# A change to a kernel

A Trainium2 kernel in Tile for eight cores. Each change is traced through the code before it is run; then its result is given, and at the end why.

## The inputs

From the reference program:

~~~python
kernel_name = 'mk_hybrid_d1_jaxref_r8_28cec6'
~~~

The reference program's inputs, by name, type and shape, before any split over the cores:

~~~text
L0_attn_a_x: bfloat16 [4, 512, 256]
L0_attn_a_w_y: bfloat16 [256, 256]
L0_attn_a_b_y: bfloat16 [256]
L0_attn_a_w_x: bfloat16 [256, 256]
L0_attn_a_b_x: bfloat16 [256]
L0_attn_a_conv_w: bfloat16 [4, 256]
L0_attn_a_conv_b: bfloat16 [256]
L0_attn_a_a_param: bfloat16 [256]
L0_attn_a_w_ig: bfloat16 [256, 256]
L0_attn_a_b_ig: bfloat16 [256]
L0_attn_a_w_ag: bfloat16 [256, 256]
L0_attn_a_b_ag: bfloat16 [256]
L0_attn_a_w_out: bfloat16 [256, 256]
L0_attn_a_b_out: bfloat16 [256]
L0_attn_b_wq: bfloat16 [256, 256]
L0_attn_b_wk: bfloat16 [256, 256]
L0_attn_b_wv: bfloat16 [256, 256]
L0_attn_b_tau: bfloat16 [1]
L0_attn_b_nu: bfloat16 [1]
L0_ffn_gate_w: bfloat16 [16, 256]
L0_ffn_w1: bfloat16 [16, 256, 176]
L0_ffn_w2: bfloat16 [16, 176, 256]
L0_ffn_sw1: bfloat16 [1, 256, 176]
L0_ffn_sw2: bfloat16 [1, 176, 256]
~~~

## The kernel

This version passes the check below. Parts that the changes do not touch are left out, as marked.

~~~python
from concourse import mybir, bass
from concourse.libnrt import (
    PhysicalAddress,
    get_dma_mask_from_physical,
    logical_to_physical_core_id,
    TRN2_NUM_CORES_PER_NODE as NODE,
)
from concourse.masks import make_identity
ACT = mybir.ActivationFunctionType
ALU = mybir.AluOpType
AX = mybir.AxisListType
F32 = mybir.dt.float32
BF = mybir.dt.bfloat16
ALL = [list(range(8))]
EPS = 1e-5
def input_shard_spec():
    return {
        "L0_attn_a_x": (("core_a", "core_b"), "hbm", None),
        "L0_attn_b_wq": ("hbm", None),
        "L0_attn_b_wk": ("hbm", None),
        "L0_attn_b_wv": ("hbm", None),
    }
_PHYS = {}
def _phys(node_id):
    if node_id not in _PHYS:
        _PHYS[node_id] = [logical_to_physical_core_id(l, node_id, trn_type="TRN2") for l in range(NODE)]
    return _PHYS[node_id]
def arms(tc):
    for arm in tc.SwitchCoreId([mybir.EngineType.Pool], n=2 * NODE):
        phys = _phys(arm.node_id_4 & 1)
        l = phys.index(arm.pa.phys)
        first = l - l % 8
        yield l % 8, arm.pa.phys, phys[first:first + 8]
def mask_of(src, dst, n, taken=0):
    free = get_dma_mask_from_physical(src, dst) & ~taken
    es = [e for e in range(16) if free >> e & 1][:n]
    assert len(es) == n
    return sum(1 << e for e in es)
def transfer(out, in_, dst, mask, sem):
    pa = PhysicalAddress.from_phys(dst)
    return bass.RemoteDMATransfer(
        dma_engine_mask=mask,
        srcs=[in_],
        dsts=[bass.Dst(out, rid=pa.rid, pnc=pa.pnc, write_sem=sem)],
    )
def kernel(tc, ins, outs):
    nc = tc.nc
    A = lambda n: ins["L0_attn_a_" + n]
    B = lambda n: ins["L0_attn_b_" + n]
    Fn = lambda n: ins["L0_ffn_" + n]
    out = outs[0]
    V, S, G, T = nc.vector, nc.scalar, nc.gpsimd, nc.tensor
    import contextlib
    with contextlib.ExitStack() as es:
        cst = es.enter_context(tc.sbuf_pool(name="cst", bufs=1))
        wk_ = es.enter_context(tc.sbuf_pool(name="wrk", bufs=2))
        ET = mybir.EngineType
# ... lines 58 to 60 left out
        def one(k, name, dt=F32):
            return ps1.tile([128, 512 if dt == F32 else 1024], dt, tag="b%d" % k, name=name)
        def tl(shape, dt, name):
            return cst.tile(shape, dt, name=name)
        def big(name="big"):
            return ps.tile([128, 1024], F32, tag="big", name=name)
        def sm(name="sm"):
            return ps.tile([128, 512], F32, tag="sm", name=name)
        def smb(name="smb"):
            return ps.tile([128, 1024], BF, tag="sm", name=name)
        def accs(name="acc"):
            return [psa.tile([128, 512], F32, tag="acc%d" % b, name=name + str(b)) for b in range(2)]
        V_ = lambda ap: ap.rearrange("p (q c) -> p c q", c=2)
# ... lines 74 to 79 left out
        def ldvec(i, n):
            nc.sync.dma_start(out=vecs[:, i, :], in_=A(n)[:].rearrange("(p c) -> p c", c=2))
# ... lines 82 to 99 left out
        tn = tl([128, 2], BF, "tn")
# ... lines 101 to 104 left out
        wo = tl([128, 2, 256], BF, "wo")
# ... lines 106 to 115 left out
        for q in range(2):
            nc.sync.dma_start(out=w1[:, 8 * q:8 * q + 8], in_=w1d[8 * q:8 * q + 8].rearrange("e (p c) h -> p e c h", c=2))
        nc.sync.dma_start(out=w1[:, 16], in_=Fn("sw1")[0].rearrange("(p c) h -> p c h", c=2))
        w2 = tl([128, 24, 256], BF, "w2")
        w2d = Fn("w2")
        nc.sync.dma_start(out=w2[:, 22, :], in_=Fn("sw2")[0, 0:128, :])
        nc.sync.dma_start(out=w2[0:48, 23, :], in_=Fn("sw2")[0, 128:176, :])
        for g in range(4):
            for q in range(4):
                nc.sync.dma_start(out=w2[32 * q:32 * q + 32, 5 * g:5 * g + 5, :], in_=w2d[4 * g + q, 0:160, :].rearrange("(c r) d -> r c d", r=32))
        for q in range(8):
            nc.sync.dma_start(out=w2[16 * q:16 * q + 16, 20:22, :], in_=w2d[:, 160:176, :].rearrange("(i q) p d -> q p i d", q=8)[q])
        fin = [tl([128, 8, 256], BF, "fin%d" % b) for b in range(2)]
        for b in range(2):
            nc.sync.dma_start(out=fin[b][:], in_=A("x")[0].rearrange("(p b) d -> p b d", p=128)[:, b].unsqueeze(1).to_broadcast([128, 8, 256]))
        S.preload_act_table_set("natural_log_exp_and_others")
        wrm = tl([128, 512], BF, "wrm")
        V.memset(wrm[:], 0.0)
        hsrc = tl([128, 2], F32, "hsrc")
        V.memset(hsrc[:, 0:1], 1.0)
        V.memset(hsrc[:, 1:2], 0.0)
        epst = tl([128, 1], F32, "epst")
        V.memset(epst[:], EPS)
        one23 = tl([128, 1], F32, "one23")
        V.memset(one23[:], 1.0 + 2.0 ** -23)
        lnh = tl([128, 1], F32, "lnh")
        V.memset(lnh[:], float(-0.6931471805599453))
        tiny = tl([128, 1], F32, "tiny")
        V.memset(tiny[:], 2.0 ** -63)
        e8 = tl([128, 1], F32, "e8")
        V.memset(e8[:], 1e-8)
        z256 = tl([128, 256], F32, "z256")
        V.memset(z256[:], 0.0)
        hsnd = tl([128, 2, 2], F32, "hsnd")
        V.memset(hsnd[:, 1], 0.0)
        hal = tl([128, 2, 2, 3], BF, "hal")
        V.memset(hal[:, 1], 0.0)
        gs8 = tl([128, 2, 8], F32, "gs8")
        V.memset(gs8[:, :, 4:8], -9.0)
        ident = tl([128, 128], BF, "ident")
        make_identity(nc, ident[:])
        def warm(n, rhs=None, early=True):
            wps = one(1, "wps") if early else sm("wps")
            for _ in range(n):
                r = wrm[:] if rhs is None else rhs
                T.matmul(out=wps[:, 0:r.shape[1]], lhsT=wrm[:, 0:128], rhs=r, start=True, stop=True)
        warm(9)
        hm = tl([128, 1], F32, "hm")
        with tc.collective(replica_groups=ALL, shared_outs=[hm[:]], sems=1, alternate_barrier_sems=True) as cc:
            for r, me, chip in arms(tc):
                cc.remote_dma_fused([transfer(hm[:], hsrc[:, r % 2:r % 2 + 1], chip[r ^ 1], mask_of(me, chip[r ^ 1], 4), cc.sems[0].sem)])
            mrow = tl([5, 256], BF, "mrow")
            G.memset(mrow[:], 1.0)
            G.affine_select(out=mrow[:, 0:3], in_=mrow[:, 0:3], pattern=[[1, 3]], compare_op=ALU.is_ge, fill=0.0, base=-3, channel_multiplier=1)
            ones = tl([1, 128], BF, "ones")
            G.memset(ones[:], 1.0)
            cc.wait_inc(cc.sems[0], 4, acquire=[hm[:]])
        row = lambda x, b: x[b] if isinstance(x, list) else x[:, b, :]
        def stats2(xin, st, mv):
            for b in range(2):
                V.bn_stats(out=st[:, b, :], in_=row(xin, b))
            for b in range(2):
                V.bn_aggr(out=mv[:, b, :], in_=st[:, b, :])
        def stats(xin, b, st, mv):
            V.bn_stats(out=st[:, b, :], in_=xin[:, b, :])
            V.bn_aggr(out=mv[:, b, :], in_=st[:, b, :])
        def rstd(mv, rs, sl):
            S.activation(out=rs[:, sl], in_=mv[:, sl, 1], func=ACT.Ln, bias=epst[:])
            S.activation(out=rs[:, sl], in_=rs[:, sl], func=ACT.Exp, scale=-0.5)
        def center(xin, xn, mv, rs, b):
            V.tensor_scalar(out=xn[:, b, :], in0=row(xin, b), scalar1=mv[:, b, 0:1], scalar2=rs[:, b:b + 1], op0=ALU.subtract, op1=ALU.mult)
        def lnt():
            return (wk_.tile([128, 2, 6], F32, name="st"), wk_.tile([128, 2, 2], F32, name="mv"),
                    wk_.tile([128, 2], F32, name="rs"), wk_.tile([128, 2, 256], BF, name="xn"))
        def transpose_b(xn, pt, b):
            for c in range(2):
                T.transpose(out=pt[:, c * 256 + b * 128:c * 256 + (b + 1) * 128], in_=V_(xn[:, b, :])[:, c], identity=ident[:])
# ... lines 193 to 198 left out
        S.activation(out=spa[:], in_=ap_, func=ACT.Abs)
        S.activation(out=spa[:], in_=spa[:], func=ACT.Exp, scale=-1.0)
        S.activation(out=spa[:], in_=spa[:], func=ACT.Ln, bias=1.0)
        S.preload_act_table_set("gelu_and_others")
        wk = [tl([128, 2, 256], BF, "wk%d" % k) for k in range(4)]
        def wkk(k):
            V.tensor_tensor(out=wk[k][:], in0=wx[:], in1=cwb[:, k:k + 1, :].to_broadcast([128, 2, 256]), op=ALU.mult)
# ... lines 206 to 208 left out
        pt = one(0, "pt", BF)
        transpose_b(xn, pt, 1)
        transpose_b(xn, pt, 0)
        wkk(3)
        V.tensor_copy(out=hal[:, 0], in_=ptv(pt)[:, :, 1, 125:128])
        hin = tl([128, 2, 3], BF, "hin")
        with tc.collective(replica_groups=ALL, shared_outs=[hin[:]], sems=1, alternate_barrier_sems=True) as cc:
            for r, me, chip in arms(tc):
                cc.remote_dma_fused([transfer(hin[:], hal[:, r % 2], chip[r ^ 1], mask_of(me, chip[r ^ 1], 4), cc.sems[0].sem)])
            G.tensor_tensor(out=brow[0:4, :], in0=cw4[:], in1=bxb[:], op=ALU.mult)
            G.tensor_scalar(out=mrow[:, 0:3], in0=mrow[:, 0:3], scalar1=hm[0:5, 0:1], scalar2=None, op0=ALU.max)
            cc.wait_inc(cc.sems[0], 4, acquire=[hin[:]])
        tri = tl([128, 128], BF, "tri")
        G.memset(tri[:], 1.0)
        G.affine_select(out=tri[:], in_=tri[:], pattern=[[1, 128]], compare_op=ALU.is_ge, fill=0.0, base=0, channel_multiplier=-1)
        qkv = tl([128, 4, 24, 32], BF, "qkv")
        G.memset(qkv[:, :, :, 16:32], 0.0)
        G.memset(qkv[:, :, 8:16, 16:18], 1.0)
        G.memset(qkv[:, :, 16:24, 16], 1.0)
        SGN = lambda: G.tensor_scalar(out=qkv[:, :, 0:8, 16], in0=qkv[:, :, 8:16, 16], scalar1=sgn[:, 0:1], scalar2=None, op0=ALU.mult)
        cbx = tl([128, 2, 4, 32], BF, "cbx")
        G.memset(cbx[:], 0.0)
        w1p = tl([128, 2, 22, 128], BF, "w1p")
        def pack(copy, g, cs=(0, 1)):
            for c in cs:
                copy(out=w1p[:, c, 5 * g:5 * g + 5, :].rearrange("p k (q r) -> p k q r", r=32), in_=w1[:, 4 * g:4 * g + 4, c, 0:160].rearrange("p q (k r) -> p k q r", r=32))
        pack(G.tensor_copy, 0)
        pack(G.tensor_copy, 1)
        pack(G.tensor_copy, 2, (0,))
        py = [one(4 + m, "py%d" % m) for m in range(2)]
        pc = [one(2 + m, "pc%d" % m) for m in range(2)]
        def tap(m, k):
            for c in range(2):
                T.matmul(out=pc[m][:, 0:256], lhsT=V_(wk[k][:, c, :])[:, m], rhs=xT[c][:, k:k + 256], start=(k == 3 and c == 0), stop=False)
# ... lines 243 to 249 left out
        V.tensor_copy(out=byf[:], in_=vecs[:, 3, :])
# ... lines 251 to 262 left out
        hb = tl([128, 2, 2], F32, "hb")
        V.tensor_scalar(out=hb[:], in0=vecs[:, 1:3, :], scalar1=0.5, scalar2=None, op0=ALU.mult)
        V.tensor_scalar(out=spm[:], in0=ap_, scalar1=0.0, scalar2=None, op0=ALU.max)
        V.tensor_tensor(out=c2[:], in0=spa[:], in1=spm[:], op=ALU.add)
        V.tensor_scalar(out=c2[:], in0=c2[:], scalar1=-4.0, scalar2=None, op0=ALU.mult)
        cv = tl([128, 2, 256], BF, "cv")
        for m in range(2):
            for k in (2, 1, 0):
                tap(m, k)
            T.matmul(out=pc[m][:, 0:256], lhsT=V_(brow[:])[:, m], rhs=mrow[:], start=False, stop=True)
            if m == 0:
                tnf = tl([128, 2], F32, "tnf")
                ntau = tl([128, 1], F32, "ntau")
                V.tensor_copy(out=tnf[:], in_=tn[:])
                V.tensor_scalar(out=ntau[:], in0=tnf[:, 0:1], scalar1=-1.0, scalar2=None, op0=ALU.mult)
                V.tensor_tensor(out=ntau[:], in0=ntau[:], in1=tnf[:, 0:1], op=ALU.min)
                sgn = tl([128, 1], F32, "sgn")
                V.tensor_scalar(out=sgn[:], in0=tnf[:, 0:1], scalar1=0.0, scalar2=None, op0=ALU.is_ge)
                V.tensor_scalar(out=sgn[:], in0=sgn[:], scalar1=-2.0, scalar2=1.0, op0=ALU.mult, op1=ALU.add)
                wide = tl([1, 1], mybir.dt.int32, "wide")
                V.tensor_scalar(out=wide[:], in0=ntau[0:1, :], scalar1=-32.0, scalar2=None, op0=ALU.is_lt)
            V.tensor_copy(out=cv[:, m], in_=pc[m][:, 0:256])
        _, wv = nc.values_load_multi_w_load_instructions(wide[0:1, 0:1], min_val=0, max_val=1, skip_runtime_bounds_check_because="the DVE wrote a comparison")
        wv = wv[0]
        th = tl([128, 2, 256], F32, "th")
        tx = tl([128, 2, 256], F32, "tx")
        pa = [[one(0, "pa00"), one(4, "pa01")], [one(5, "pa10"), one(6, "pa11")]]
        def gate(g, m):
            w = (wag, wig)[g]
            for c in range(2):
                T.matmul(out=pa[g][m][:, 0:256], lhsT=V_(w[:, c, :])[:, m], rhs=cv[:, c, :], start=c == 0, stop=c == 1)
        SGN()
        warm(3, wk[0][:, 0, :])
        a = tl([128, 2, 256], F32, "a")
        a2 = tl([128, 2, 256], F32, "a2")
        mu = tl([128, 2, 256], F32, "mu")
        nx = tl([128, 2, 256], F32, "nx")
        hh = tl([128, 2, 256], F32, "hh")
        ca = tl([128, 2, 256], F32, "ca")
        hy = tl([128, 2, 256], BF, "hy")
        cy = tl([128, 2, 256], BF, "cy")
        for m in range(2):
            gate(0, m)
            S.activation(out=th[:, m, :], in_=pa[0][m][:, 0:256], func=ACT.Tanh, bias=hb[:, 0, m:m + 1], scale=0.5)
        for m in range(2):
            S.activation(out=a[:, m, :], in_=th[:, m, :], func=ACT.Exp, bias=c2[:, m:m + 1], scale=c2[:, m:m + 1])
            V.scalar_tensor_tensor(out=a2[:, m, 0:1], in0=a[:, m, 0:1], scalar=hm[:, 0:1], in1=a[:, m, 0:1], op0=ALU.mult, op1=ALU.mult)
            V.tensor_tensor(out=a2[:, m, 1:256], in0=a[:, m, 1:256], in1=a[:, m, 1:256], op=ALU.mult)
        for m in range(2):
            gate(1, m)
            S.activation(out=tx[:, m, :], in_=pa[1][m][:, 0:256], func=ACT.Tanh, bias=hb[:, 1, m:m + 1], scale=0.5)
            V.scalar_tensor_tensor(out=nx[:, m], in0=tx[:, m], scalar=1.0, in1=cv[:, m], op0=ALU.add, op1=ALU.mult)
        S.preload_act_table_set("natural_log_exp_and_others")
        for m in range(2):
            V.tensor_tensor_scan(out=ca[:, m, :], data0=a[:, m, :], data1=z256[:], initial=1.0, op0=ALU.mult, op1=ALU.add)
        V.tensor_tensor(out=cy[:], in0=ca[:], in1=yg[:], op=ALU.mult)
        for m in range(2):
            S.activation(out=mu[:, m], in_=a2[:, m], func=ACT.Ln, bias=one23[:], scale=-1.0)
            S.activation(out=mu[:, m], in_=mu[:, m], func=ACT.Exp, scale=0.5, bias=lnh[:])
            V.tensor_tensor(out=nx[:, m], in0=nx[:, m], in1=mu[:, m], op=ALU.mult)
            V.tensor_tensor_scan(out=hh[:, m, :], data0=a[:, m, :], data1=nx[:, m, :], initial=0.0, op0=ALU.mult, op1=ALU.add)
        V.tensor_copy(out=hsnd[:, 0], in_=hh[:, :, 255])
        h0 = tl([128, 2], F32, "h0")
        with tc.collective(replica_groups=ALL, shared_outs=[h0[:]], sems=1, alternate_barrier_sems=True) as cc:
            for r, me, chip in arms(tc):
                cc.remote_dma_fused([transfer(h0[:], hsnd[:, r % 2], chip[r ^ 1], mask_of(me, chip[r ^ 1], 4), cc.sems[0].sem)])
            cc.wait_inc(cc.sems[0], 4, acquire=[h0[:]])
        V.tensor_tensor(out=hy[:, 0], in0=hh[:, 0], in1=yg[:, 0], op=ALU.mult)
        V.tensor_tensor(out=hy[:, 1], in0=hh[:, 1], in1=yg[:, 1], op=ALU.mult)
        wo2 = tl([128, 2, 256], BF, "wo2")
        for c in range(2):
            V.tensor_scalar(out=wo2[:, c, :], in0=wo[:, c, :], scalar1=h0[:, c:c + 1], scalar2=None, op0=ALU.mult)
        gwT = tl([128, 2, 16], BF, "gwT")
        wT = tl([128, 2, 384], BF, "wT")
        pg = one(2, "pg", BF)
        for c in range(2):
            T.transpose(out=pg[:, c * 16:(c + 1) * 16], in_=V_(gw[:])[:, c], identity=ident[0:16, 0:16])
        pw = one(7, "pw", BF)
        for i in range(3):
            for c in range(2):
                T.transpose(out=pw[:, c * 384 + i * 128:c * 384 + (i + 1) * 128], in_=V_(wqkv[:, i, :])[:, c], identity=ident[:])
        warm(23)
        S.copy(out=gwT[:], in_=pg[:, 0:32].rearrange("p (c e) -> p c e", c=2))
        S.copy(out=wT[:], in_=pw[:, 0:768].rearrange("p (c e) -> p c e", c=2))
        for c in range(2):
            S.copy(out=w1p[:, c, 20:22, :].rearrange("p k (q r) -> p (k q) r", r=16), in_=w1[:, 0:16, c, 160:176])
        pack(S.copy, 2, (1,))
        pack(S.copy, 3)
        x1 = tl([128, 2, 256], F32, "x1")
        es1.close()
        psa = es.enter_context(tc.psum_pool(name="psa", bufs=1))
        es2 = es.enter_context(contextlib.ExitStack())
        ps = es2.enter_context(tc.psum_pool(name="ps", bufs=2))
        po = accs("po")
        for b in range(2):
            o = po[b][:, 0:256]
            T.matmul(out=o, lhsT=ones[:], rhs=bo[:], start=True, stop=False)
            T.matmul(out=o, lhsT=ident[:], rhs=x0[:, b, :], start=False, stop=False)
            for c in range(2):
                T.matmul(out=o, lhsT=hy[:, c, b * 128:(b + 1) * 128], rhs=wo[:, c, :], start=False, stop=False)
        for b in range(2):
            for c in range(2):
                T.matmul(out=po[b][:, 0:256], lhsT=cy[:, c, b * 128:(b + 1) * 128], rhs=wo2[:, c, :], start=False, stop=c == 1)
        warm(14, cy[:, 0, :], False)
        ln = lnt()
        pov = [po[b][:, 0:256] for b in range(2)]
        stats2(pov, ln[0], ln[1])
        MASKS = [[i] * 32 for i in range(4)] + [[4 + 2 * i] * 16 + [5 + 2 * i] * 16 for i in range(2)]
        ORD = [23, 22] + list(range(22))
        def w1chunk(ch, c):
            if ch < 22:
                return w1p[:, c, ch, :]
            return w1[:, 16, c, 0:128] if ch == 22 else w1[:, 16, c, 128:176]
        cbt = tl([128, 6, 256], BF, "cbt")
        hid = tl([128, 24, 256], BF, "hid")
        def moe(xin, ln, emit, idle=lambda: None, post=lambda b: None, lull=(0, 0)):
            st, mv, rs, xn = ln
            rstd(mv, rs, slice(0, 2))
            S.preload_act_table_set("silu_and_others")
            center(xin, xn, mv, rs, 0)
            center(xin, xn, mv, rs, 1)
            xt = wk_.tile([128, 2, 256], BF, name="xt")
            for b in range(2):
                pt = smb("pt")
                transpose_b(xn, pt, b)
                if b == 0:
                    warm(lull[0], xn[:, 0, :], False)
                V.tensor_copy(out=xt[:, :, b * 128:(b + 1) * 128], in_=ptv(pt)[:, :, b])
            warm(lull[1], xn[:, 0, :], False)
            pg = sm("pgate")
# ... lines 393 to 395 left out
            s = wk_.tile([128, 2, 16], F32, name="s")
            S.activation(out=s[:], in_=pg[:, 0:32].rearrange("p (b e) -> p b e", b=2), func=ACT.Tanh, scale=0.5)
            idle()
            def up(q):
                pw = big("pw1")
                for j in range(4):
                    ch = ORD[q * 4 + j]
                    n = 48 if ch == 23 else 128
                    for c in range(2):
                        T.matmul(out=pw[0:n, j * 256:(j + 1) * 256], lhsT=w1chunk(ch, c), rhs=xt[:, c, :], start=c == 0, stop=c == 1)
                if q > 0:
                    S.activation(out=hid[:, q * 4:q * 4 + 4, :], in_=pw[:].rearrange("p (j t) -> p j t", j=4), func=ACT.Silu)
                else:
                    S.activation(out=hid[0:48, 0, :], in_=pw[0:48, 0:256], func=ACT.Silu)
                    S.activation(out=hid[:, 1:4, :], in_=pw[:, 256:1024].rearrange("p (j t) -> p j t", j=3), func=ACT.Silu)
            sv = s[:].rearrange("p b (g i j) -> p (b g) i j", i=2, j=2)
            mx = wk_.tile([128, 8, 2], F32, name="mx")
            sp = wk_.tile([128, 8, 2], F32, name="sp")
            t1 = wk_.tile([128, 8], F32, name="t1")
            t2 = wk_.tile([128, 8], F32, name="t2")
            tp = wk_.tile([128, 2, 16], F32, name="tp")
            g8 = wk_.tile([128, 2, 8], F32, name="g8")
            m8 = wk_.tile([128, 2, 8], F32, name="m8")
            dn = wk_.tile([128, 2], F32, name="dn")
            cbm = wk_.tile([128, 2, 16], F32, name="cbm")
# ... lines 421 to 436 left out
            V.reciprocal(out=dn[:], in_=dn[:])
            dnb = lambda n: dn[:].unsqueeze(2).unsqueeze(3).to_broadcast([128, 2, 4, n])
            V.tensor_tensor(out=cbx[:, :, :, 0:4], in0=cbm[:].rearrange("p b (i q) -> p b q i", q=4), in1=dnb(4), op=ALU.mult)
            for i in range(2):
# ... lines 441 to 444 left out
            for b in range(2):
                T.transpose(out=pct[:, b * 128:(b + 1) * 128], in_=cbx[:, b].rearrange("p q s -> p (q s)"), identity=ident[:])
            ct = wk_.tile([128, 256], BF, name="ct")
            V.tensor_copy(out=ct[:], in_=pct[:, 0:256])
            ac = accs("ac")
            def down(ks, b):
                for k in ks:
                    ch = ORD[k]
                    n = 48 if ch == 23 else 128
                    T.matmul(out=ac[b][:, 0:256], lhsT=hid[0:n, k, b * 128:(b + 1) * 128], rhs=w2[0:n, ch, :], start=k == 0, stop=k == 23)
            def weigh(lo, hi, n):
                for k in range(lo, hi):
                    V.stream_shuffle(out=cbt[:, k, :].bitcast(F32), in_=ct[:].bitcast(F32), mask=MASKS[k])
                w = cbt[:, lo:hi, :] if n == hi - lo else cbt[:, lo:hi, :].to_broadcast([128, n, 256])
                h = hid[:, 2 + 5 * lo:2 + 5 * lo + n, :]
                V.tensor_tensor(out=h, in0=h, in1=w, op=ALU.mult)
            up(4)
            down([0, 1], 0)
            down([0, 1], 1)
            up(5)
            S.preload_act_table_set("natural_log_exp_and_others")
# ... lines 466 to 468 left out
            for g in range(2):
                for b in range(2):
                    down(range(2 + 5 * g, 7 + 5 * g), b)
            down(range(12, 24), 0)
            emit(0, ac[0][:, 0:256])
            down(range(12, 24), 1)
            post(0)
            emit(1, ac[1][:, 0:256])
            post(1)
        x2 = tl([128, 2, 256], F32, "x2")
        l2 = lnt()
        def emit1(b, p):
            V.tensor_tensor(out=x2[:, b, :], in0=p, in1=x1[:, b, :], op=ALU.add)
            stats(x2, b, l2[0], l2[1])
            rstd(l2[1], l2[2], slice(b, b + 1))
            center(x2, l2[3], l2[1], l2[2], b)
        def keep():
            for b in range(2):
                S.copy(out=x1[:, b, :], in_=pov[b])
        xa = []
        def post1(b):
            pt = smb("pt3")
            transpose_b(l2[3], pt, b)
            xt3 = tl([128, 2, 128], BF, "xt3%d" % b)
            S.copy(out=xt3[:], in_=ptv(pt)[:, :, b])
            x_ = tl([128, 2, 2, 128], BF, "xa%d" % b)
            xa.append(x_)
            with tc.collective(replica_groups=ALL, shared_outs=[x_[:]], sems=1, alternate_barrier_sems=True) as cc:
                for r, me, chip in arms(tc):
                    m1 = mask_of(me, chip[r ^ 1], 8)
                    m2 = mask_of(me, me, 8, m1)
                    cc.remote_dma_fused([transfer(x_[:, r % 2], xt3[:], chip[r ^ 1], m1, cc.sems[0].sem),
                                         transfer(x_[:, r % 2], xt3[:], me, m2, cc.sems[0].sem)])
                cc.wait_inc(cc.sems[0], 16, acquire=[x_[:]])
        moe(pov, ln, emit1, keep, post1)
        qkT = tl([128, 4, 512], BF, "qkT")
        pqs, sss = [], []
        pvr = accs("pvr")[0]
        for b in range(2):
            pq = big("pq")
            for hf in range(2):
                for c in range(2):
                    T.matmul(out=pq[:, hf * 512:hf * 512 + 256], lhsT=xa[b][:, hf, c, :], rhs=wT[:, c, 0:256], start=c == 0, stop=c == 1)
            pqs.append(pq[:].rearrange("p (t x) -> p t x", t=2)[:, :, 0:256])
            sss.append(wk_.tile([128, 2, 16], F32, name="ss"))
        for b in range(2):
            for hf in range(2):
                for c in range(2):
                    T.matmul(out=pvr[:, (2 * hf + b) * 128:(2 * hf + b) * 128 + 128], lhsT=xa[b][:, hf, c, :], rhs=wT[:, c, 256:384], start=c == 0, stop=c == 1)
        def invnorm(ss, mid=None, *m):
            S.activation(out=ss, in_=ss, func=ACT.Ln, bias=tiny[:])
            S.activation(out=ss, in_=ss, func=ACT.Exp, scale=0.5)
            if mid is not None:
                mid(*m)
            S.activation(out=ss, in_=ss, func=ACT.Ln, bias=e8[:])
            S.activation(out=ss, in_=ss, func=ACT.Exp, scale=-1.0)
        def square(b):
            sq = wk_.tile([128, 2, 256], F32, name="sq")
            S.activation(out=sq[:], in_=pqs[b], func=ACT.Square)
            V.tensor_reduce(out=sss[b][:].rearrange("p t h -> p (t h)"), in_=sq[:].rearrange("p t (h d) -> p (t h) d", d=16), axis=AX.X, op=ALU.add)
        def scale_qk(b):
            V.tensor_tensor(out=qkv[:, b:4:2, 0:16, 0:16], in0=pqs[b].rearrange("p t (h d) -> p t h d", d=16), in1=sss[b][:].unsqueeze(3).to_broadcast([128, 2, 16, 16]), op=ALU.mult)
        def flip(b):
            qT_ = qkT[:].rearrange("p g (t b x) -> p t g b x", t=2, b=2)
            for i, z in enumerate("qk"):
                pt = smb("pt" + z) if b == 0 else ps.tile([128, 2048], BF, tag="big", name="pt" + z)
                for t in range(2):
                    for g in range(2):
                        T.transpose(out=pt[:, (2 * t + g) * 128:(2 * t + g + 1) * 128], in_=qkv[:, 2 * t + b, (2 * i + g) * 4:(2 * i + g + 1) * 4, :].rearrange("p h d -> p (h d)"), identity=ident[:])
                o, n = qT_[:, :, 2 * i:2 * i + 2, b], pt[:, 0:512].rearrange("p (t g x) -> p t g x", t=2, g=2)
                if i == 0:
                    V.tensor_scalar(out=o, in0=n, scalar1=tnf[:, 0:1], scalar2=None, op0=ALU.mult)
                else:
                    S.copy(out=o, in_=n)
        vsq = tl([128, 32, 16], F32, "vsq")
        vss = tl([128, 32], F32, "vss")
        vr = pvr[:, 0:512].rearrange("p (h d) -> p h d", d=16)
        def scale_v():
            V.tensor_scalar(out=vss[:], in0=vss[:], scalar1=1e-8, scalar2=None, op0=ALU.add)
            V.reciprocal(out=vss[:], in_=vss[:])
            V.tensor_scalar(out=vss[:], in0=vss[:], scalar1=tnf[:, 1:2], scalar2=None, op0=ALU.mult)
            V.tensor_tensor(out=qkv[:, :, 16:24, 0:16], in0=pvr[:, 0:512].rearrange("p (t h d) -> p t h d", t=4, d=16), in1=vss[:].rearrange("p (t h) -> p t h", t=4).unsqueeze(3).to_broadcast([128, 4, 8, 16]), op=ALU.mult)
        square(0)
        invnorm(sss[0][:], square, 1)
        scale_qk(0)
        invnorm(sss[1][:])
        S.activation(out=vsq[:], in_=vr, func=ACT.Square)
        scale_qk(1)
        for b in range(2):
            flip(b)
        V.tensor_reduce(out=vss[:], in_=vsq[:], axis=AX.X, op=ALU.add)
        ms = tl([128, 512], F32, "ms")
        mx = tl([128, 4, 8], F32, "mx")
        with tc.If(wv > 0):
            for tb in range(4):
                n = (tb + 1) * 128
# ... lines 565 to 580 left out
        OFF = [0, 512, 1024, 896]
        pT = tl([128, 8, 1280], BF, "pT")
        att = tl([128, 2, 4, 64], BF, "att")
        rec = tl([128, 4, 8], F32, "rec")
        atr = [tl([128, 2, 2, 64], BF, "atr%d" % g) for g in range(2)]
        x3 = tl([128, 2, 256], F32, "x3")
        def scores(hd, kb, o):
            g, j = hd // 4, hd % 4
            T.matmul(out=o, lhsT=qkT[32 * j:32 * j + 32, 2 + g, kb * 128:(kb + 1) * 128], rhs=qkT[32 * j:32 * j + 32, g, kb * 128:512], start=True, stop=True)
        def probs(s):
            sl = 4 * (s % 2) + 2 * (s // 2)
            A, B_ = sl, sl + 1
# ... lines 593 to 620 left out
        def pvmm(s):
            for t in range(2):
                sl, hd = 4 * (s % 2) + 2 * (s // 2) + t, 4 * (s // 2) + 2 * (s % 2) + t
                for qb in range(4):
                    for kb in range(qb + 1):
                        o = OFF[kb] + (qb - kb) * 128
                        T.matmul(out=pv[qb // 2][:, (qb % 2) * 256 + hd * 32:(qb % 2) * 256 + hd * 32 + 17], lhsT=pT[:, sl, o:o + 128], rhs=qkv[:, kb, 16 + hd, 0:17], start=kb == 0, stop=kb == qb)
        l3 = lnt()
        def send(g):
            pvv = [pv[i][:].rearrange("p (q h d) -> p q h d", q=2, d=32)[:, :, 4 * g:4 * g + 4] for i in range(2)]
            rr = [rec[:, 2 * i:2 * i + 2, 4 * g:4 * g + 4] for i in range(2)]
            for i in range(2):
                V.reciprocal(out=rr[i], in_=pvv[i][:, :, :, 16])
            for i in range(2):
                V.tensor_tensor(out=att[:, g, 2 * i:2 * i + 2].rearrange("p q (h d) -> p q h d", d=16), in0=pvv[i][:, :, :, 0:16], in1=rr[i].unsqueeze(3).to_broadcast([128, 2, 4, 16]), op=ALU.mult)
            with tc.collective(replica_groups=ALL, shared_outs=[atr[g][:]], sems=1, alternate_barrier_sems=True) as cc:
                for r, me, chip in arms(tc):
                    p = r % 2
                    m1 = mask_of(me, chip[r ^ 1], 8)
                    m2 = mask_of(me, me, 8, m1)
                    cc.remote_dma_fused([transfer(atr[g][:, p], att[:, g, 2 * (1 - p):2 * (1 - p) + 2], chip[r ^ 1], m1, cc.sems[0].sem),
                                         transfer(atr[g][:, p], att[:, g, 2 * p:2 * p + 2], me, m2, cc.sems[0].sem)])
                cc.wait_inc(cc.sems[0], 16, acquire=[atr[g][:]])
        st3 = tl([128, 2, 2, 6], F32, "st3")
        def add3(g, b):
            V.tensor_tensor(out=x3[:, b, :].rearrange("p (s c) -> p s c", s=2)[:, :, 64 * g:64 * g + 64], in0=x2[:, b, :].rearrange("p (s c) -> p s c", s=2)[:, :, 64 * g:64 * g + 64],
                            in1=atr[g][:, :, b, :], op=ALU.add)
        def stat3(g, b):
            V.bn_stats(out=st3[:, b, g, :], in_=x3[:, b, :].rearrange("p (s c) -> p s c", s=2)[:, :, 64 * g:64 * g + 64])
# ... lines 650 to 652 left out
        bk = lambda: ps3.tile([128, 512], F32, tag="sb", name="sb")[:]
# ... lines 654 to 664 left out
        stat3(0, 0)
        stat3(0, 1)
        pvmm(3)
        send(1)
        es3.close()
        ps = es.enter_context(tc.psum_pool(name="ps4", bufs=2))
        warm(15, att[:, 1].rearrange("p q c -> p (q c)"), False)
        for b in range(2):
            add3(1, b)
        for b in range(2):
            stat3(1, b)
        for b in range(2):
            V.bn_aggr(out=l3[1][:, b, :], in_=st3[:, b])
        yo = [tl([128, 256], BF, "yo%d" % b) for b in range(2)]
        def emit2(b, p):
            V.tensor_tensor(out=yo[b][:], in0=p, in1=x3[:, b, :], op=ALU.add)
        moe(x3, l3, emit2, lull=(0, 3))
        ov = out[:, :, :].rearrange("b t d -> (b t) d").rearrange("(r k p) d -> p r k d", p=128, k=2)
        with tc.collective(replica_groups=ALL, shared_outs=[fin[0][:], fin[1][:]], sems=2, alternate_barrier_sems=True) as cc:
            for b in range(2):
                for r, me, chip in arms(tc):
                    cc.remote_dma_fused([transfer(fin[b][:, r], yo[b][:], chip[0], mask_of(me, chip[0], 16 if r < 4 else 8), cc.sems[b].sem)])
                for r, me, chip in arms(tc):
                    if r == 0:
                        cc.wait_inc(cc.sems[b], 96, acquire=[fin[b][:]])
                with tc.If(pid == 0):
                    nc.sync.dma_start(out=ov[:, :, b], in_=fin[b][:])
~~~

## The check

Each version is built for the chip and then run in the instruction-level simulator with its race detector on. The run must end, and the outputs must be finite and agree with the reference within bounds. A version can fail by a data race, a semaphore race, a deadlock, NaN or inf, wrong values, a read of memory that it has not written, or a refusal by the build. The simulator fills memory that was never written with NaN and refuses most reads of bytes that still belong to an earlier tile. Tile gives a tile its slot at its first write; tiles of one tag take their slots in the order in which the code first writes them, while other ready work may be reordered; a deadlock over slots is found when the kernel is built. The race detector takes semaphore waits and drains, with what follows from them, as order. Queue order serves between TensorE's matmuls and transposes, except in the row-tile case below; on another engine it does not order a compute instruction's write after an earlier compute instruction's read, whatever the distance. It also counts as data races, when nothing orders them, two engines on one PSUM bank and 32-partition quadrant, reads included; two matmuls from different row tiles of one tiling mode into one bank and quadrant; and two Pool instructions in which different Q7 cores both read or both write the same 16 partitions, the cores being counted from each operand's start partition. A wait on an engine's compute instruction covers its earlier compute instructions. Most reads of SBUF or PSUM bytes last written under another tensor's name are refused, padding included.

## Change 1, to the kernel above

~~~diff
--- before.py
+++ after.py
@@ -125,9 +125,10 @@
                 nc.sync.dma_start(out=w2[32 * q:32 * q + 32, 5 * g:5 * g + 5, :], in_=w2d[4 * g + q, 0:160, :].rearrange("(c r) d -> r c d", r=32))
         for q in range(8):
             nc.sync.dma_start(out=w2[16 * q:16 * q + 16, 20:22, :], in_=w2d[:, 160:176, :].rearrange("(i q) p d -> q p i d", q=8)[q])
-        fin = [tl([128, 8, 256], BF, "fin%d" % b) for b in range(2)]
-        for b in range(2):
-            nc.sync.dma_start(out=fin[b][:], in_=A("x")[0].rearrange("(p b) d -> p b d", p=128)[:, b].unsqueeze(1).to_broadcast([128, 8, 256]))
+        fin = [tl([128, 8, 256], BF, "fin0")] + [tl([128, 8, 128], BF, "fin%d" % i) for i in (1, 2)]
+        for i in range(3):
+            n = 128 if i else 256
+            nc.sync.dma_start(out=fin[i][:], in_=A("x")[0].rearrange("(p b) d -> p b d", p=128)[:, 0, 0:n].unsqueeze(1).to_broadcast([128, 8, n]))
         S.preload_act_table_set("natural_log_exp_and_others")
         wrm = tl([128, 512], BF, "wrm")
         V.memset(wrm[:], 0.0)
@@ -142,8 +143,6 @@
         V.memset(lnh[:], float(-0.6931471805599453))
         tiny = tl([128, 1], F32, "tiny")
         V.memset(tiny[:], 2.0 ** -63)
-        e8 = tl([128, 1], F32, "e8")
-        V.memset(e8[:], 1e-8)
         z256 = tl([128, 256], F32, "z256")
         V.memset(z256[:], 0.0)
         hsnd = tl([128, 2, 2], F32, "hsnd")
@@ -152,6 +151,10 @@
         V.memset(hal[:, 1], 0.0)
         gs8 = tl([128, 2, 8], F32, "gs8")
         V.memset(gs8[:, :, 4:8], -9.0)
+        lne8 = tl([128, 1], F32, "lne8")
+        V.memset(lne8[:], -18.420680743952367)
+        cen = tl([128, 2, 128], BF, "cen")
+        V.memset(cen[:, 1], -1.0 / 256)
         ident = tl([128, 128], BF, "ident")
         make_identity(nc, ident[:])
         def warm(n, rhs=None, early=True):
@@ -221,6 +224,7 @@
         tri = tl([128, 128], BF, "tri")
         G.memset(tri[:], 1.0)
         G.affine_select(out=tri[:], in_=tri[:], pattern=[[1, 128]], compare_op=ALU.is_ge, fill=0.0, base=0, channel_multiplier=-1)
+        G.tensor_scalar(out=cen[:, 0], in0=ident[:], scalar1=-1.0 / 256, scalar2=None, op0=ALU.add)
         qkv = tl([128, 4, 24, 32], BF, "qkv")
         G.memset(qkv[:, :, :, 16:32], 0.0)
         G.memset(qkv[:, :, 8:16, 16:18], 1.0)
@@ -270,29 +274,28 @@
             for k in (2, 1, 0):
                 tap(m, k)
             T.matmul(out=pc[m][:, 0:256], lhsT=V_(brow[:])[:, m], rhs=mrow[:], start=False, stop=True)
-            if m == 0:
-                tnf = tl([128, 2], F32, "tnf")
-                ntau = tl([128, 1], F32, "ntau")
-                V.tensor_copy(out=tnf[:], in_=tn[:])
-                V.tensor_scalar(out=ntau[:], in0=tnf[:, 0:1], scalar1=-1.0, scalar2=None, op0=ALU.mult)
-                V.tensor_tensor(out=ntau[:], in0=ntau[:], in1=tnf[:, 0:1], op=ALU.min)
-                sgn = tl([128, 1], F32, "sgn")
-                V.tensor_scalar(out=sgn[:], in0=tnf[:, 0:1], scalar1=0.0, scalar2=None, op0=ALU.is_ge)
-                V.tensor_scalar(out=sgn[:], in0=sgn[:], scalar1=-2.0, scalar2=1.0, op0=ALU.mult, op1=ALU.add)
-                wide = tl([1, 1], mybir.dt.int32, "wide")
-                V.tensor_scalar(out=wide[:], in0=ntau[0:1, :], scalar1=-32.0, scalar2=None, op0=ALU.is_lt)
             V.tensor_copy(out=cv[:, m], in_=pc[m][:, 0:256])
-        _, wv = nc.values_load_multi_w_load_instructions(wide[0:1, 0:1], min_val=0, max_val=1, skip_runtime_bounds_check_because="the DVE wrote a comparison")
-        wv = wv[0]
+        tnf = tl([128, 2], F32, "tnf")
+        ntau = tl([128, 1], F32, "ntau")
+        V.tensor_copy(out=tnf[:], in_=tn[:])
+        V.tensor_scalar(out=ntau[:], in0=tnf[:, 0:1], scalar1=-1.0, scalar2=None, op0=ALU.mult)
+        V.tensor_tensor(out=ntau[:], in0=ntau[:], in1=tnf[:, 0:1], op=ALU.min)
+        sgn = tl([128, 1], F32, "sgn")
+        V.tensor_scalar(out=sgn[:], in0=tnf[:, 0:1], scalar1=0.0, scalar2=None, op0=ALU.is_ge)
+        V.tensor_scalar(out=sgn[:], in0=sgn[:], scalar1=-2.0, scalar2=1.0, op0=ALU.mult, op1=ALU.add)
+        wide = tl([1, 1], mybir.dt.int32, "wide")
+        V.tensor_scalar(out=wide[:], in0=ntau[0:1, :], scalar1=-32.0, scalar2=None, op0=ALU.is_lt)
         th = tl([128, 2, 256], F32, "th")
         tx = tl([128, 2, 256], F32, "tx")
         pa = [[one(0, "pa00"), one(4, "pa01")], [one(5, "pa10"), one(6, "pa11")]]
-        def gate(g, m):
+        def gate(g, m, cs):
             w = (wag, wig)[g]
-            for c in range(2):
+            for c in cs:
                 T.matmul(out=pa[g][m][:, 0:256], lhsT=V_(w[:, c, :])[:, m], rhs=cv[:, c, :], start=c == 0, stop=c == 1)
         SGN()
-        warm(3, wk[0][:, 0, :])
+        for g in range(2):
+            for m in range(2):
+                gate(g, m, (0,))
         a = tl([128, 2, 256], F32, "a")
         a2 = tl([128, 2, 256], F32, "a2")
         mu = tl([128, 2, 256], F32, "mu")
@@ -302,16 +305,18 @@
         hy = tl([128, 2, 256], BF, "hy")
         cy = tl([128, 2, 256], BF, "cy")
         for m in range(2):
-            gate(0, m)
+            gate(0, m, (1,))
             S.activation(out=th[:, m, :], in_=pa[0][m][:, 0:256], func=ACT.Tanh, bias=hb[:, 0, m:m + 1], scale=0.5)
         for m in range(2):
             S.activation(out=a[:, m, :], in_=th[:, m, :], func=ACT.Exp, bias=c2[:, m:m + 1], scale=c2[:, m:m + 1])
             V.scalar_tensor_tensor(out=a2[:, m, 0:1], in0=a[:, m, 0:1], scalar=hm[:, 0:1], in1=a[:, m, 0:1], op0=ALU.mult, op1=ALU.mult)
             V.tensor_tensor(out=a2[:, m, 1:256], in0=a[:, m, 1:256], in1=a[:, m, 1:256], op=ALU.mult)
         for m in range(2):
-            gate(1, m)
+            gate(1, m, (1,))
             S.activation(out=tx[:, m, :], in_=pa[1][m][:, 0:256], func=ACT.Tanh, bias=hb[:, 1, m:m + 1], scale=0.5)
             V.scalar_tensor_tensor(out=nx[:, m], in0=tx[:, m], scalar=1.0, in1=cv[:, m], op0=ALU.add, op1=ALU.mult)
+        _, wv = nc.values_load_multi_w_load_instructions(wide[0:1, 0:1], min_val=0, max_val=1, skip_runtime_bounds_check_because="the DVE wrote a comparison")
+        wv = wv[0]
         S.preload_act_table_set("natural_log_exp_and_others")
         for m in range(2):
             V.tensor_tensor_scan(out=ca[:, m, :], data0=a[:, m, :], data1=z256[:], initial=1.0, op0=ALU.mult, op1=ALU.add)
@@ -329,6 +334,7 @@
             cc.wait_inc(cc.sems[0], 4, acquire=[h0[:]])
         V.tensor_tensor(out=hy[:, 0], in0=hh[:, 0], in1=yg[:, 0], op=ALU.mult)
         V.tensor_tensor(out=hy[:, 1], in0=hh[:, 1], in1=yg[:, 1], op=ALU.mult)
+        pack(G.tensor_copy, 3)
         wo2 = tl([128, 2, 256], BF, "wo2")
         for c in range(2):
             V.tensor_scalar(out=wo2[:, c, :], in0=wo[:, c, :], scalar1=h0[:, c:c + 1], scalar2=None, op0=ALU.mult)
@@ -341,13 +347,19 @@
         for i in range(3):
             for c in range(2):
                 T.transpose(out=pw[:, c * 384 + i * 128:c * 384 + (i + 1) * 128], in_=V_(wqkv[:, i, :])[:, c], identity=ident[:])
-        warm(23)
+        warm(19)
         S.copy(out=gwT[:], in_=pg[:, 0:32].rearrange("p (c e) -> p c e", c=2))
-        S.copy(out=wT[:], in_=pw[:, 0:768].rearrange("p (c e) -> p c e", c=2))
+        wTa = tl([128, 2, 384], BF, "wTa")
+        S.copy(out=wTa[:], in_=pw[:, 0:768].rearrange("p (c e) -> p c e", c=2))
+        pcen = [one(3, "pcen0"), one(5, "pcen1")]
+        for c in range(2):
+            for k in range(2):
+                T.matmul(out=pcen[c][:, 0:384], lhsT=cen[:, (c + k) % 2], rhs=wTa[:, k, :], start=k == 0, stop=k == 1)
         for c in range(2):
             S.copy(out=w1p[:, c, 20:22, :].rearrange("p k (q r) -> p (k q) r", r=16), in_=w1[:, 0:16, c, 160:176])
         pack(S.copy, 2, (1,))
-        pack(S.copy, 3)
+        for c in range(2):
+            S.copy(out=wT[:, c, :], in_=pcen[c][:, 0:384])
         x1 = tl([128, 2, 256], F32, "x1")
         es1.close()
         psa = es.enter_context(tc.psum_pool(name="psa", bufs=1))
@@ -358,8 +370,9 @@
             o = po[b][:, 0:256]
             T.matmul(out=o, lhsT=ones[:], rhs=bo[:], start=True, stop=False)
             T.matmul(out=o, lhsT=ident[:], rhs=x0[:, b, :], start=False, stop=False)
-            for c in range(2):
-                T.matmul(out=o, lhsT=hy[:, c, b * 128:(b + 1) * 128], rhs=wo[:, c, :], start=False, stop=False)
+        for c in range(2):
+            for b in range(2):
+                T.matmul(out=po[b][:, 0:256], lhsT=hy[:, c, b * 128:(b + 1) * 128], rhs=wo[:, c, :], start=False, stop=False)
         for b in range(2):
             for c in range(2):
                 T.matmul(out=po[b][:, 0:256], lhsT=cy[:, c, b * 128:(b + 1) * 128], rhs=wo2[:, c, :], start=False, stop=c == 1)
@@ -375,7 +388,7 @@
             return w1[:, 16, c, 0:128] if ch == 22 else w1[:, 16, c, 128:176]
         cbt = tl([128, 6, 256], BF, "cbt")
         hid = tl([128, 24, 256], BF, "hid")
-        def moe(xin, ln, emit, idle=lambda: None, post=lambda b: None, lull=(0, 0)):
+        def moe(xin, ln, emit, idle=lambda: None, post=lambda b: None, lull=(0, 0), split=False):
             st, mv, rs, xn = ln
             rstd(mv, rs, slice(0, 2))
             S.preload_act_table_set("silu_and_others")
@@ -447,11 +460,16 @@
             ct = wk_.tile([128, 256], BF, name="ct")
             V.tensor_copy(out=ct[:], in_=pct[:, 0:256])
             ac = accs("ac")
-            def down(ks, b):
+            parts = [[(ac[0], 0, 256)], [(ac[1], 0, 256)]]
+            if split:
+                parts[1] = [(ac[1], 0, 128), (sm("ac2"), 128, 256)]
+            def down(ks, b, which=None):
                 for k in ks:
                     ch = ORD[k]
                     n = 48 if ch == 23 else 128
-                    T.matmul(out=ac[b][:, 0:256], lhsT=hid[0:n, k, b * 128:(b + 1) * 128], rhs=w2[0:n, ch, :], start=k == 0, stop=k == 23)
+                    for i, (t, lo, hi) in enumerate(parts[b]):
+                        if which in (None, i):
+                            T.matmul(out=t[:, 0:hi - lo], lhsT=hid[0:n, k, b * 128:(b + 1) * 128], rhs=w2[0:n, ch, lo:hi], start=k == 0, stop=k == 23)
             def weigh(lo, hi, n):
                 for k in range(lo, hi):
                     V.stream_shuffle(out=cbt[:, k, :].bitcast(F32), in_=ct[:].bitcast(F32), mask=MASKS[k])
@@ -471,24 +489,34 @@
                     down(range(2 + 5 * g, 7 + 5 * g), b)
             down(range(12, 24), 0)
             emit(0, ac[0][:, 0:256])
-            down(range(12, 24), 1)
-            post(0)
-            emit(1, ac[1][:, 0:256])
-            post(1)
+            if split:
+                for i, (t, lo, hi) in enumerate(parts[1]):
+                    down(range(12, 24), 1, i)
+                    emit(1 + i, t[:, 0:hi - lo])
+            else:
+                down(range(12, 18), 1)
+                post(0)
+                down(range(18, 24), 1)
+                emit(1, ac[1][:, 0:256])
+                post(1)
         x2 = tl([128, 2, 256], F32, "x2")
+        x2b = tl([128, 2, 256], BF, "x2b")
         l2 = lnt()
+        psum2 = []
+        def full2(b):
+            V.tensor_tensor(out=x2[:, b, :], in0=psum2[b], in1=x1[:, b, :], op=ALU.add)
+            stats(x2, b, l2[0], l2[1])
         def emit1(b, p):
-            V.tensor_tensor(out=x2[:, b, :], in0=p, in1=x1[:, b, :], op=ALU.add)
-            stats(x2, b, l2[0], l2[1])
-            rstd(l2[1], l2[2], slice(b, b + 1))
-            center(x2, l2[3], l2[1], l2[2], b)
+            psum2.append(p)
+            V.tensor_tensor(out=x2b[:, b, :], in0=p, in1=x1[:, b, :], op=ALU.add)
+            full2(b)
         def keep():
             for b in range(2):
                 S.copy(out=x1[:, b, :], in_=pov[b])
         xa = []
         def post1(b):
             pt = smb("pt3")
-            transpose_b(l2[3], pt, b)
+            transpose_b(x2b, pt, b)
             xt3 = tl([128, 2, 128], BF, "xt3%d" % b)
             S.copy(out=xt3[:], in_=ptv(pt)[:, :, b])
             x_ = tl([128, 2, 2, 128], BF, "xa%d" % b)
@@ -501,6 +529,17 @@
                                          transfer(x_[:, r % 2], xt3[:], me, m2, cc.sems[0].sem)])
                 cc.wait_inc(cc.sems[0], 16, acquire=[x_[:]])
         moe(pov, ln, emit1, keep, post1)
+        sd = tl([128, 2], F32, "sd")
+        S.activation(out=sd[:], in_=l2[1][:, :, 1], func=ACT.Ln, bias=epst[:])
+        S.activation(out=sd[:], in_=sd[:], func=ACT.Exp, scale=0.5, bias=lne8[:])
+        e8s = tl([128, 2, 2], F32, "e8s")
+        with tc.collective(replica_groups=ALL, shared_outs=[e8s[:]], sems=1, alternate_barrier_sems=True) as cc:
+            for r, me, chip in arms(tc):
+                m1 = mask_of(me, chip[r ^ 1], 4)
+                m2 = mask_of(me, me, 4, m1)
+                cc.remote_dma_fused([transfer(e8s[:, r % 2], sd[:], chip[r ^ 1], m1, cc.sems[0].sem),
+                                     transfer(e8s[:, r % 2], sd[:], me, m2, cc.sems[0].sem)])
+            cc.wait_inc(cc.sems[0], 8, acquire=[e8s[:]])
         qkT = tl([128, 4, 512], BF, "qkT")
         pqs, sss = [], []
         pvr = accs("pvr")[0]
@@ -515,13 +554,15 @@
             for hf in range(2):
                 for c in range(2):
                     T.matmul(out=pvr[:, (2 * hf + b) * 128:(2 * hf + b) * 128 + 128], lhsT=xa[b][:, hf, c, :], rhs=wT[:, c, 256:384], start=c == 0, stop=c == 1)
-        def invnorm(ss, mid=None, *m):
-            S.activation(out=ss, in_=ss, func=ACT.Ln, bias=tiny[:])
-            S.activation(out=ss, in_=ss, func=ACT.Exp, scale=0.5)
+        def invnorm(b, mid=None, *m):
+            ss = sss[b]
+            S.activation(out=ss[:], in_=ss[:], func=ACT.Ln, bias=tiny[:])
+            S.activation(out=ss[:], in_=ss[:], func=ACT.Exp, scale=0.5)
             if mid is not None:
                 mid(*m)
-            S.activation(out=ss, in_=ss, func=ACT.Ln, bias=e8[:])
-            S.activation(out=ss, in_=ss, func=ACT.Exp, scale=-1.0)
+            for t in range(2):
+                S.activation(out=ss[:, t], in_=ss[:, t], func=ACT.Ln, bias=e8s[:, t, b:b + 1])
+            S.activation(out=ss[:], in_=ss[:], func=ACT.Exp, scale=-1.0)
         def square(b):
             sq = wk_.tile([128, 2, 256], F32, name="sq")
             S.activation(out=sq[:], in_=pqs[b], func=ACT.Square)
@@ -544,14 +585,14 @@
         vss = tl([128, 32], F32, "vss")
         vr = pvr[:, 0:512].rearrange("p (h d) -> p h d", d=16)
         def scale_v():
-            V.tensor_scalar(out=vss[:], in0=vss[:], scalar1=1e-8, scalar2=None, op0=ALU.add)
+            V.tensor_tensor(out=vss[:].rearrange("p (t h) -> p t h", t=4), in0=vss[:].rearrange("p (t h) -> p t h", t=4), in1=e8s[:].rearrange("p t b -> p (t b)").unsqueeze(2).to_broadcast([128, 4, 8]), op=ALU.add)
             V.reciprocal(out=vss[:], in_=vss[:])
             V.tensor_scalar(out=vss[:], in0=vss[:], scalar1=tnf[:, 1:2], scalar2=None, op0=ALU.mult)
             V.tensor_tensor(out=qkv[:, :, 16:24, 0:16], in0=pvr[:, 0:512].rearrange("p (t h d) -> p t h d", t=4, d=16), in1=vss[:].rearrange("p (t h) -> p t h", t=4).unsqueeze(3).to_broadcast([128, 4, 8, 16]), op=ALU.mult)
         square(0)
-        invnorm(sss[0][:], square, 1)
+        invnorm(0, square, 1)
         scale_qk(0)
-        invnorm(sss[1][:])
+        invnorm(1)
         S.activation(out=vsq[:], in_=vr, func=ACT.Square)
         scale_qk(1)
         for b in range(2):
@@ -665,27 +706,32 @@
         stat3(0, 0)
         stat3(0, 1)
         pvmm(3)
+        for wps in [bk()]:
+            for _ in range(2):
+                T.matmul(out=wps, lhsT=wrm[:, 0:128], rhs=wrm[:], start=True, stop=True)
         send(1)
         es3.close()
         ps = es.enter_context(tc.psum_pool(name="ps4", bufs=2))
-        warm(15, att[:, 1].rearrange("p q c -> p (q c)"), False)
+        warm(16, att[:, 1].rearrange("p q c -> p (q c)"), False)
         for b in range(2):
             add3(1, b)
         for b in range(2):
             stat3(1, b)
         for b in range(2):
             V.bn_aggr(out=l3[1][:, b, :], in_=st3[:, b])
-        yo = [tl([128, 256], BF, "yo%d" % b) for b in range(2)]
-        def emit2(b, p):
-            V.tensor_tensor(out=yo[b][:], in0=p, in1=x3[:, b, :], op=ALU.add)
-        moe(x3, l3, emit2, lull=(0, 3))
+        COL = [(0, 0, 256), (1, 0, 128), (1, 128, 256)]
+        yo = [tl([128, hi - lo], BF, "yo%d" % i) for i, (b, lo, hi) in enumerate(COL)]
+        def emit2(i, p):
+            b, lo, hi = COL[i]
+            V.tensor_tensor(out=yo[i][:], in0=p, in1=x3[:, b, lo:hi], op=ALU.add)
+        moe(x3, l3, emit2, lull=(0, 3), split=True)
         ov = out[:, :, :].rearrange("b t d -> (b t) d").rearrange("(r k p) d -> p r k d", p=128, k=2)
-        with tc.collective(replica_groups=ALL, shared_outs=[fin[0][:], fin[1][:]], sems=2, alternate_barrier_sems=True) as cc:
-            for b in range(2):
+        with tc.collective(replica_groups=ALL, shared_outs=[f[:] for f in fin], sems=3, alternate_barrier_sems=True) as cc:
+            for i, (b, lo, hi) in enumerate(COL):
                 for r, me, chip in arms(tc):
-                    cc.remote_dma_fused([transfer(fin[b][:, r], yo[b][:], chip[0], mask_of(me, chip[0], 16 if r < 4 else 8), cc.sems[b].sem)])
+                    cc.remote_dma_fused([transfer(fin[i][:, r], yo[i][:], chip[0], mask_of(me, chip[0], 16 if r < 4 else 8), cc.sems[i].sem)])
                 for r, me, chip in arms(tc):
                     if r == 0:
-                        cc.wait_inc(cc.sems[b], 96, acquire=[fin[b][:]])
+                        cc.wait_inc(cc.sems[i], 96, acquire=[fin[i][:]])
                 with tc.If(pid == 0):
-                    nc.sync.dma_start(out=ov[:, :, b], in_=fin[b][:])
+                    nc.sync.dma_start(out=ov[:, :, b, lo:hi], in_=fin[i][:])
~~~

### Trace

1. The hunks, in order.
 - `fin`: two [128,8,256] tiles become fin0 [128,8,256] and fin1, fin2 [128,8,128], each preloaded by DMA from `A("x")`.
 - `e8` goes; `lne8` [128,1] and `cen` [128,2,128] BF come; Pool writes `cen[:, 0]`.
 - The `tnf`/`ntau`/`sgn`/`wide` block leaves the `m == 0` branch; the register load of `wide` moves behind the gates.
 - `gate` takes `cs`; c=0 is issued for all four `pa` tiles (b0, b4, b5, b6), c=1 later; `warm(3)` goes.
 - `pack(…, 3)` moves from ScalarE to Pool, after the h0 collective.
 - `wTa` takes the old `wT` copy; `pcen` (tags b3, b5) takes centred weights; `wT` comes from there.
 - The `hy` matmuls are reordered.
 - `moe` gains `split`: `ac2` (tag sm), `parts`, `which`.
 - The first moe's post is placed between downs; `x2b` replaces `l2[3]`.
 - A new collective fills `e8s` from `sd`; `invnorm` and `scale_v` use it.
 - Two warm matmuls go into an `sb` tile; three `yo` tiles and sems=3 at the end.

2. fin preload. The source is `[:, 0, 0:n]`, [128,n], unsqueezed to [128,8,n]; the destination is [128,8,n]. For i=0 n=256, for i=1,2 n=128. Shapes agree, and the bytes per partition total 4096+2048+2048 = 8192, as before.

3. `cen`. VectorE writes `cen[:, 1]` with -1/256; Pool writes `cen[:, 0]` as ident - 1/256. Are the values exact in bf16? 1-2^-8 needs eight significant bits, which bf16 holds, and -2^-8 is a power of two. Pool touches SBUF only, from partition 0 over all 128, so each Q7 core keeps its own partitions. Both halves are written before the `pcen` matmuls, and those reads are tracked through the tile.

4. `tnf` block. `SGN()` reads `sgn` as a closure variable; the assignment now stands after the loop and still before `SGN()`. `wide` is written by `op0=ALU.is_lt` before the load; `wv` is assigned before `tc.If(wv > 0)`. Nothing printed between the old and new load positions uses `wv`. Closed.

5. Gates. First pass: g=0,m=0 opens pa00 (b0) with start at c=0; then pa01 (b4), pa10 (b5), pa11 (b6). Do four open groups clear each other's bits? The Trainium skill's PSUM page says a first matmul clears its whole 2 KiB bank on the quadrants written; each group here has its own bank. The second pass adds c=1 with start false and stop true. `cv[:, 0]` and `cv[:, 1]` are both copied before the first gate. Tanh reads pa[0][m] only after its c=1 matmul, through the tile dependency. The earlier first write of b5 waits on readers of the earlier tile of that tag; `py` also sits on b4, where pa01 follows it, and b5 is its twin. No printed reader of `py` stands after the gates.

6. `pack(G.tensor_copy, 3)`. It writes w1p[:, c, 15:20]; the ScalarE copies left write 20:22, and 10:15 for c=1. The ranges are disjoint, the operands are SBUF, and the start partition is 0. All of it precedes the first `w1chunk` matmul.

7. `pcen`. b3 was `pc[1]`, last printed read is the copy into `cv`; b5 was pa10, last read by Tanh. c=0: k=0 uses cen 0, k=1 uses cen 1. c=1: k=0 uses cen 1, k=1 uses cen 0. The diagonal block is I-1/256 and the other -1/256, so the output is W minus its mean over all 256 inputs, whichever way the channels are split. 384 fp32 columns fit one bank. `wT[:, c, :]` takes [128,384], and both c are written before use.

8. `hy` reorder. po[0] and po[1] are separate acc tags; start is only on `ones`. The last matmul with `stop=c == 1` still comes from `cy`. Closed.

9. Algebra of the removed normalisation. Formerly xn=(x-mean)·r, and q=xn·W. Now x times the centred W gives q'=q/r. Then q/(|q|+1e-8) equals q'/(|q'|+1e-8/r). `sd` = exp(0.5·ln(var+EPS) - 18.42068) = 1e-8·sqrt(var+eps), which is 1e-8/r. For q and k this matches. For v, is `vss` a norm when 1e-8 is added? The lines between the reduce and `scale_v` are left out; if it were a sum of squares the scale would not cancel. The shared 1e-8 after a root in `invnorm` fits a norm, but the printed lines do not settle it. `e8` too has no printed reader left.

10. Indices. Receiver half r%2 holds that core's two b columns: e8s[p,hf,b]. `sss[b][:, t]` with t=hf takes `e8s[:, t, b:b+1]`. In `pvr`, block 2·hf+b; flattening "p t b" gives 2·t+b. Agreement holds for all four blocks.

11. New collective. Four engines to the partner and four others to itself: each core receives 4+4=8, and waits for 8. The hm transfer, 4 engines and wait 4, shows one count per engine. `sd` reads `l2[1]` after both `bn_aggr`; `lne8` is memset. `e8s` halves 0 and 1 are both filled before the acquire ends. The natural_log set was preloaded after `up(5)`.

12. `x2b` and the first moe. emit1(0) writes x2b[:,0], then x2 and stats, both from ac[0]; TensorE meanwhile writes ac[1] (acc1), another bank. The post(0) transposes use an sm tile amid the open ac[1] group; another bank again, so its bits stay. `pvr` on acc0 must wait for both reads of ac[0], which the tile release covers. `l2[2]` and `l2[3]` are never written, so take no slot. Rounding x2 instead of xn to bf16 gives a similar relative error; the added rounding of wTa is of bf16 size.

13. `split`. parts[1] = ac[1] columns 0:128, and ac2 for 128:256. At k=0 both start, k=1 both continue; k=2..11 run with which None; k=12..23 run for i=0, then i=1, and both stop at k=23. Each part gets 24 terms. Could ac2 deadlock the sm tag with its two slots? pt, pt, pgate and the printed lull warm are written earlier and have readers or end; the allocation of `pct` is left out, but its transposes and the `ct` copy precede `down`. No printed sm tile is first written after ac2 in the second moe, as post is empty. emit(1) reads the acc1 bank while ac2 takes TensorE writes: different banks.

14. The `sb` warm. `bk()` is called before `es3.close()`; `wrm` is memset; the two matmuls overwrite one bank in TensorE queue order, with full rows. No reader is needed.

15. Final collective. For i=0,1,2 each core sends yo[i] into fin[i][:, r]; 4·16+4·8 = 96 per semaphore, and each i has its own. `emit2(2)` writes yo[2] from x3[:,1,128:256]. Stores go to ov[:, :, 0, 0:256], ov[:, :, 1, 0:128] and ov[:, :, 1, 128:256], covering the output once. Shapes are [128,8,n] on both sides.

16. Space: cen 512, wTa 1536, x2b 1024 bytes plus small tiles, about 3 KiB of growth; the total cannot be formed, but the printed large tiles stay far from 208 KiB.

17. Weighing: no fault is certain on the printed lines. The riskiest new access is the read of `e8s` as bias and addend, closed by `cc.wait_inc(cc.sems[0], 8, acquire=[e8s[:]])` against 4+4 increments. The remaining doubt is the unseen treatment of `vss`, and some precision. The forecast is a pass.

Verdict before the run: it passes the check (chance of passing: 80 in 100).

### Result

The version passed the check.

## Why change 1 passed

A near version read memory that it had not written, or went out of bounds:

~~~text
concourse.bass_interp.WorkerFailure: Worker process crashed during simulation: 1 (exit code 1), 2 (exit code 1), 3 (exit code 1), 4 (exit code 1), 5 (exit code 1), 6 (exit code 1), 8 (exit code 1)
Worker 1 raised RuntimeError: Attempt to read data for sbuf tensor cen_206 (id: 37) accessed memory that's uninitialized
(The other workers' errors are in this exception's `raised`, and on stderr.)
~~~

From that version to this one:

~~~diff
--- before.py
+++ after.py
@@ -225,4 +225,5 @@
         G.memset(tri[:], 1.0)
         G.affine_select(out=tri[:], in_=tri[:], pattern=[[1, 128]], compare_op=ALU.is_ge, fill=0.0, base=0, channel_multiplier=-1)
+        G.tensor_scalar(out=cen[:, 0], in0=ident[:], scalar1=-1.0 / 256, scalar2=None, op0=ALU.add)
         qkv = tl([128, 4, 24, 32], BF, "qkv")
         G.memset(qkv[:, :, :, 16:32], 0.0)
@@ -361,5 +362,4 @@
             S.copy(out=wT[:, c, :], in_=pcen[c][:, 0:384])
         x1 = tl([128, 2, 256], F32, "x1")
-        G.tensor_scalar(out=cen[:, 0], in0=ident[:], scalar1=-1.0 / 256, scalar2=None, op0=ALU.add)
         es1.close()
         psa = es.enter_context(tc.psum_pool(name="psa", bufs=1))
~~~

The place that could most easily have broken is the write of `cen[:, 0]`. `V.memset(cen[:, 1], -1.0 / 256)` fills only the second half. The first half comes solely from `G.tensor_scalar(out=cen[:, 0], in0=ident[:], scalar1=-1.0 / 256, scalar2=None, op0=ALU.add)`.

The reader is `T.matmul(out=pcen[c][:, 0:384], lhsT=cen[:, (c + k) % 2], ...)`. At c=0, k=0 the index is 0, so the very first of these matmuls reads that half. Here the Pool write stands right after `tri`, well before the matmuls in code order. Tile therefore records a true dependency, and TensorE waits for Pool.

In the near version the same line stood after `x1 = tl(...)`, below the matmuls and the `wT` copies. Tile takes dependencies from the order in which the code writes the instructions, so the late write could only be ordered after the earlier reads. The first matmul met bytes that nothing had written. The message names exactly that tensor: `sbuf tensor cen_206 ... accessed memory that's uninitialized`. The two versions differ in nothing but this line's position.

The deciding rule, that a read must follow its write in code order, comes from the code and the message; the statement of the check says that unwritten memory is refused.

On a chip. No chip run of this version is shown, and a pass in the simulator leaves that open.

The trace in hindsight. Step 3 decided it: "Both halves are written before the `pcen` matmuls", the order that the near version broke. Step 17 named the `e8s` read as the riskiest access instead.

Step 10 is loosely worded in "Receiver half r%2 holds that core's two b columns"; r is the sender in `transfer(e8s[:, r % 2], sd[:], ...)`. The indices still agree.

The sum 4+4 = 8 for `e8s` and 4·16+4·8 = 96 at the end both recount. The bf16 claim of step 3 holds: 1-1/256 = 255/256 needs eight bits. Step 12 is wrong to speak of "the added rounding of wTa": `wTa` is a bf16 copy of the bf16 tile `pw` and rounds nothing. The added rounding is that of `wT`, copied to bf16 from the fp32 `pcen` tiles.

Steps 9 (`vss`) and 13 (`pct`) rested on left-out lines. The result settles that the values stay within the check's bounds and that the build found no slot deadlock.

To carry over. When a change adds a constant tile filled in parts by different instructions, check that every part's write stands in the code before the first read of that part.
